# Pacing of the second half's expert-row scatters on the GPSIMD queue

A Trainium2 kernel in raw Bass, reviewed for correctness before it was run.

## The reference

~~~python
import numpy as np
import jax
import jax.numpy as jnp
def _softmax(x, axis=-1):
    return jax.nn.softmax(x, axis=axis)
def _gelu(x):
    return jax.nn.gelu(x, approximate=True)
def _silu(x):
    return jax.nn.silu(x)
def _sigmoid(x):
    return jax.nn.sigmoid(x)
def _layernorm(x, axis=-1, eps=1e-05):
    m = jnp.mean(x, axis=axis, keepdims=True)
    v = jnp.var(x, axis=axis, keepdims=True)
    return (x - m) / jnp.sqrt(v + eps)
def _scatter_add(tgt, idx, src, axis=0):
    return tgt.at[idx].add(src)
def _segment_sum(src, seg, n):
    return jax.ops.segment_sum(src, seg, n)
kernel_name = 'mk_adaln_d1_jaxref_r8_ff7227'
def setup_inputs(seed: int=0):
    np.random.seed(seed)
    _w = jnp.asarray
    def _L0_attn_setup():
        import jax, jax.numpy as jnp
        import numpy as np
        B_, L_, DM, DIN, DXB, DS, DC, DTR = (2, 512, 256, 512, 128, 16, 4, 128)
        key = jax.random.key(seed)
        ks = jax.random.split(key, 12)
        s = lambda k, shape, sc=0.02: jax.random.normal(k, shape, jnp.float32) * sc
        dt = jnp.exp(jax.random.uniform(ks[9], (DIN,), jnp.float32) * (np.log(0.1) - np.log(0.001)) + np.log(0.001))
        bdt = dt + jnp.log(-jnp.expm1(-dt))
        A_log = jnp.log(jnp.tile(jnp.arange(1, DS + 1, dtype=jnp.float32), (DIN, 1)))
        return {'hidden_states': jax.random.normal(ks[0], (B_, L_, DM), jnp.float32), 'Wx': s(ks[1], (DXB, DM)), 'bx': jnp.zeros((DXB,), jnp.float32), 'Wz': s(ks[2], (DIN, DM)), 'bz': jnp.zeros((DIN,), jnp.float32), 'conv_w': s(ks[3], (DIN, 1, DC), 0.2), 'conv_b': jnp.zeros((DIN,), jnp.float32), 'WB': s(ks[4], (DXB, DM)), 'WC': s(ks[5], (DIN, DM)), 'Wdt_down': s(ks[6], (DTR, DM)), 'Wdt': s(ks[7], (DIN, DTR), DTR ** (-0.5)), 'bdt': bdt, 'A_log': A_log, 'D': jnp.ones((DIN,), jnp.float32), 'Wout': s(ks[8], (DM, DIN)), 'bout': jnp.zeros((DM,), jnp.float32)}
    _L0_attn_in = _L0_attn_setup()
    def _L0_ffn_setup():
        import jax, jax.numpy as jnp
        import numpy as np
        NUM_EXPERTS = 8
        TOP_K = 2
        EMB = 256
        MLP = 512
        B, S = (4, 128)
        key = jax.random.key(seed)
        ks = jax.random.split(key, 5)
        scale_x = 1.0
        return {'x': jax.random.normal(ks[0], (B, S, EMB), dtype=jnp.float32), 'gate_kernel': jax.random.normal(ks[1], (EMB, NUM_EXPERTS), dtype=jnp.float32) / np.sqrt(EMB), 'w0_kernel': jax.random.normal(ks[2], (NUM_EXPERTS, EMB, MLP), dtype=jnp.float32) / np.sqrt(EMB), 'w1_kernel': jax.random.normal(ks[3], (NUM_EXPERTS, EMB, MLP), dtype=jnp.float32) / np.sqrt(EMB), 'wo_kernel': jax.random.normal(ks[4], (NUM_EXPERTS, MLP, EMB), dtype=jnp.float32) / np.sqrt(MLP)}
    _L0_ffn_in = _L0_ffn_setup()
    _L0_c = _w((lambda *s: np.random.randn(*s).astype(np.float32) * 0.05)(2, 256))
    _L0_wmod = _w((lambda *s: np.random.randn(*s).astype(np.float32) * 0.05)(256, 6 * 256) * 256 ** (-0.5))
    _d = {'L0_attn_hidden_states': _L0_attn_in['hidden_states'], 'L0_attn_Wx': _L0_attn_in['Wx'], 'L0_attn_bx': _L0_attn_in['bx'], 'L0_attn_Wz': _L0_attn_in['Wz'], 'L0_attn_bz': _L0_attn_in['bz'], 'L0_attn_conv_w': _L0_attn_in['conv_w'], 'L0_attn_conv_b': _L0_attn_in['conv_b'], 'L0_attn_WB': _L0_attn_in['WB'], 'L0_attn_WC': _L0_attn_in['WC'], 'L0_attn_Wdt_down': _L0_attn_in['Wdt_down'], 'L0_attn_Wdt': _L0_attn_in['Wdt'], 'L0_attn_bdt': _L0_attn_in['bdt'], 'L0_attn_A_log': _L0_attn_in['A_log'], 'L0_attn_D': _L0_attn_in['D'], 'L0_attn_Wout': _L0_attn_in['Wout'], 'L0_attn_bout': _L0_attn_in['bout'], 'L0_ffn_gate_kernel': _L0_ffn_in['gate_kernel'], 'L0_ffn_w0_kernel': _L0_ffn_in['w0_kernel'], 'L0_ffn_w1_kernel': _L0_ffn_in['w1_kernel'], 'L0_ffn_wo_kernel': _L0_ffn_in['wo_kernel'], 'L0_c': _L0_c, 'L0_wmod': _L0_wmod}
    _x0 = _d['L0_attn_hidden_states']
    _d['L0_attn_hidden_states'] = jax.random.normal(jax.random.fold_in(jax.random.key(seed), 1), (2, 1024, 256), dtype=_x0.dtype)
    del _x0
    return _d
def reference(L0_attn_hidden_states, L0_attn_Wx, L0_attn_bx, L0_attn_Wz, L0_attn_bz, L0_attn_conv_w, L0_attn_conv_b, L0_attn_WB, L0_attn_WC, L0_attn_Wdt_down, L0_attn_Wdt, L0_attn_bdt, L0_attn_A_log, L0_attn_D, L0_attn_Wout, L0_attn_bout, L0_ffn_gate_kernel, L0_ffn_w0_kernel, L0_ffn_w1_kernel, L0_ffn_wo_kernel, L0_c, L0_wmod):
    def _L0_attn_ref(hidden_states, Wx, bx, Wz, bz, conv_w, conv_b, WB, WC, Wdt_down, Wdt, bdt, A_log, D, Wout, bout):
        import jax, jax.numpy as jnp
        import numpy as np
        B_, L_, DM, DIN, DXB, DS, DC, DTR = (2, 512, 256, 512, 128, 16, 4, 128)
        b, l, dm = hidden_states.shape
        din, ds = A_log.shape
        dxb = Wx.shape[0]
        nBh = dxb // ds
        nCh = din // ds
        ng = nCh // nBh
        ch = din // nCh
        x = hidden_states @ Wx.T + bx
        z = hidden_states @ Wz.T + bz
        A = -jnp.exp(A_log)
        Bm = (hidden_states @ WB.T).reshape(b, l, nBh, ds)
        Bm = jnp.repeat(Bm, ng, axis=2)
        Cm = (hidden_states @ WC.T).reshape(b, l, nCh, ds)
        dt_lin = hidden_states @ Wdt_down.T @ Wdt.T + bdt
        delta = jax.nn.softplus(dt_lin + bdt)
        x = jnp.repeat(x.reshape(b, l, nBh, ds), ng, axis=2).reshape(b, l, din)
        xc = x.transpose(0, 2, 1)
        xc = jax.lax.conv_general_dilated(xc, conv_w, (1,), [(DC - 1, 0)], dimension_numbers=('NCH', 'OIH', 'NCH'), feature_group_count=din)
        u = jax.nn.silu(xc + conv_b[None, :, None]).transpose(0, 2, 1)
        u_t = u.transpose(1, 0, 2)
        d_t = delta.transpose(1, 0, 2)
        B_t = Bm.transpose(1, 0, 2, 3)
        C_t = Cm.transpose(1, 0, 2, 3)
        def step(h, inp):
            ut, dt_, bt, ct = inp
            dA = jnp.exp(dt_[..., None] * A)
            dBu = ((dt_ * ut).reshape(b, nCh, ch, 1) * bt[:, :, None, :]).reshape(b, din, ds)
            h = dA * h + dBu
            y = (h.reshape(b, nCh, ch, ds) * ct[:, :, None, :]).sum(-1).reshape(b, din)
            return (h, y)
        h0 = jnp.zeros((b, din, ds), hidden_states.dtype)
        _, ys = jax.lax.scan(step, h0, (u_t, d_t, B_t, C_t))
        y = ys.transpose(1, 0, 2)
        y = (y + u * D) * jax.nn.silu(z)
        return y @ Wout.T + bout
    def _L0_ffn_ref(x, gate_kernel, w0_kernel, w1_kernel, wo_kernel):
        import jax, jax.numpy as jnp
        import numpy as np
        NUM_EXPERTS = 8
        TOP_K = 2
        EMB = 256
        MLP = 512
        B, S = (4, 128)
        gate_logits = jnp.einsum('bsd,de->bse', x, gate_kernel)
        top_k_weights, top_k_indices = jax.lax.top_k(gate_logits, TOP_K)
        top_k_weights = jax.nn.softmax(top_k_weights.astype(jnp.float32), axis=-1).astype(x.dtype)
        one_hot = jax.nn.one_hot(top_k_indices, NUM_EXPERTS, dtype=x.dtype)
        combine = jnp.einsum('bsk,bske->bse', top_k_weights, one_hot)
        h0 = jnp.einsum('bsd,edm->bsem', x, w0_kernel)
        h1 = jnp.einsum('bsd,edm->bsem', x, w1_kernel)
        inter = jax.nn.silu(h0) * h1
        out = jnp.einsum('bse,bsem,emd->bsd', combine, inter, wo_kernel)
        return out
    x = L0_attn_hidden_states
    mod = (_silu(L0_c) @ L0_wmod).reshape(L0_c.shape[0], 6, 1, -1)
    sa, ca, ga, sb, cb, gb = (mod[:, 0], mod[:, 1], mod[:, 2], mod[:, 3], mod[:, 4], mod[:, 5])
    ga = (2 * (ga >= 0) - 1) * jnp.maximum(jnp.abs(ga), 0.25)
    gb = (2 * (gb >= 0) - 1) * jnp.maximum(jnp.abs(gb), 0.25)
    h = _layernorm(x, axis=-1) * (1 + ca) + sa
    x = x + ga * _L0_attn_ref(h, L0_attn_Wx, L0_attn_bx, L0_attn_Wz, L0_attn_bz, L0_attn_conv_w, L0_attn_conv_b, L0_attn_WB, L0_attn_WC, L0_attn_Wdt_down, L0_attn_Wdt, L0_attn_bdt, L0_attn_A_log, L0_attn_D, L0_attn_Wout, L0_attn_bout)
    h = _layernorm(x, axis=-1) * (1 + cb) + sb
    x = x + gb * _L0_ffn_ref(h, L0_ffn_gate_kernel, L0_ffn_w0_kernel, L0_ffn_w1_kernel, L0_ffn_wo_kernel)
    return x
_drawn_inputs = setup_inputs
def setup_inputs(seed=0):
    import zlib
    import numpy as np
    out = dict(_drawn_inputs(seed))
    spreads = {'L0_attn_bx': (0.0, 0.8),
     'L0_attn_bz': (0.0, 0.8),
     'L0_attn_conv_b': (0.0, 0.8),
     'L0_attn_D': (1.0, 0.6),
     'L0_attn_bout': (0.0, 2.0)}
    factors = {'L0_attn_Wx': 8.0,
     'L0_attn_Wz': 8.0,
     'L0_attn_conv_w': 8.0,
     'L0_attn_WB': 8.0,
     'L0_attn_WC': 8.0,
     'L0_attn_Wdt_down': 8.0,
     'L0_attn_Wdt': 8.0,
     'L0_attn_bdt': 8.0,
     'L0_attn_A_log': 8.0,
     'L0_attn_Wout': 8.0,
     'L0_ffn_gate_kernel': 8.0,
     'L0_ffn_w0_kernel': 8.0,
     'L0_ffn_w1_kernel': 8.0,
     'L0_ffn_wo_kernel': 8.0}
    for name, (base, spread) in spreads.items():
        noise = np.random.default_rng([zlib.crc32(name.encode()), seed]).standard_normal(out[name].shape)
        drawn = base * np.exp(spread * noise) if base else spread * noise
        out[name] = jnp.asarray(drawn.astype(out[name].dtype))
    for name, factor in factors.items():
        out[name] = (out[name] * factor).astype(out[name].dtype)
    return out
~~~

## The kernel before

This version passed the check below.

Parts that the change does not touch are left out, as marked.

~~~python
import itertools
from contextlib import ExitStack
import numpy as np
import concourse.bass as bass
from concourse import mybir
F32 = mybir.dt.float32
BF16 = mybir.dt.bfloat16
U32 = mybir.dt.uint32
I32 = mybir.dt.int32
ALU = mybir.AluOpType
ACT = mybir.ActivationFunctionType
AX = mybir.AxisListType
P = 128
NB = 2
L = 1024
DM = 256
DIN = 512
DXB = 128
DS = 16
DC = 4
NE = 8
MLP = 512
T = NB * L
NT = T // P
NTB = L // P
KD = DM // P
CH = DIN // P
HF = 512
BLK = P // DS
NG = NB * CH
GS = NG * DS
HC = P // DS
HB = P // (DIN // DXB) // DS
PARTS = 3
KM = MLP // P
LAG = 4
RC = 4
HR = 4
PR = 2
PW = 6
SHARED = (2, 6, 10, 14)
OWN = DS - len(SHARED)
NS = (2 * T - NE) // P + NE
EPS = 1e-5
XW = DM + 5
BX, CB, BDT, DD, BZ, CW, AL = 0, CH, 2 * CH, 3 * CH, 4 * CH, 5 * CH, 5 * CH + CH * DC
NCOL = AL + DIN // BLK
CI8, CIS, CYW, CTRI = P, P + NE, P + NE + NS, P + NE + NS + 2 * P - BLK
SPAIRS = (NS - 3) // 2
RT = T + P
XR = NE * RT + 8 * P
TQ = 4
GROUPS = ((0, NTB), (NTB, NT))
NQ = len(GROUPS)
S1 = NG // 2 * DS
RING = S1 + 8
NX = NS - NE
assert NS % 2 and NS - T * 2 // P <= 8
def adaln_mamba_moe(nc, x, cols, rows, consts, sels, cT, wmod, wx, wz, wB, wC, wdd, wdt, wout, gate, w0, w1, wo, out):
    ctx = ExitStack()
    with ctx:
        def sb(name, shape, dt=F32):
            return ctx.enter_context(nc.sbuf_tensor(name, shape, dt))
        def sem(name):
            return ctx.enter_context(nc.semaphore(name))
        xs_dram = nc.dram_tensor("expert_in_scratch", (XR, XW), F32, kind="Internal").ap()
        rows_dram = nc.dram_tensor("mod_rows_scratch", (NB, 4 * DM), F32, kind="Internal").ap()
        B_dram = nc.dram_tensor("B_parts_scratch", (NG, PARTS, 32, L), BF16, kind="Internal").ap()
        A_dram = nc.dram_tensor("A_scratch", (DIN, DS), F32, kind="Internal").ap()
        C_dram = nc.dram_tensor("C_scratch", (NB * DIN, L), F32, kind="Internal").ap()
        du_dram = nc.dram_tensor("du_scratch", (NG, P, L), F32, kind="Internal").ap()
        PS = ctx.enter_context(nc.psum_tensor("PS", [P, 8, HF], F32))
# ... lines 73 to 116 left out
        Y = sb("Y", [P, NB * CH * L])
        POOL = 2 * NE * KD * MLP + NT * XW
# ... lines 119 to 189 left out
        ohs = take(NT * NE, BF16).rearrange("p (t n) -> p t n", t=NT)
        sums = take(NQ * NE + NE, BF16).rearrange("p (q n) -> p q n", n=NE)
        gsum = take(NQ * NE).rearrange("p (q n) -> p q n", q=NQ)
        place = take(NT * NE).rearrange("p (t n) -> p t n", t=NT)
        posf = take(2 * NT).rearrange("p (i t) -> p i t", i=2)
# ... lines 195 to 243 left out
        we_in = [sem(f"we_in{e}") for e in range(0, NE, 2)]
        sent, xg_in = [sem(f"sent{q}") for q in range(NQ)], [sem("xg_in0"), sem("xg_in1")]
        xT_mm, xT_done, h0_mm, h01_mm, sil_done, inter_done = (sem(n) for n in ("xT_mm", "xT_done", "h0_mm", "h01_mm", "sil_done", "inter_done"))
        iT_mm, iT_done, oe_mm, yo_done = (sem(n) for n in ("iT_mm", "iT_done", "oe_mm", "yo_done"))
# ... lines 248 to 251 left out
        ident_by_in, wdt_in, wz_in, placed_w = (sem(n) for n in ("ident_by_in", "wdt_in", "wz_in", "placed_w"))
        placed, known, arrived, tails_out = (
            sem(n) for n in ("placed", "known", "arrived", "tails_out"))
        def o_bank(t):
            return 6 + t % 2 if t < NTB else t % 4
# ... lines 257 to 276 left out
        def _(sp):
# ... lines 278 to 388 left out
            def C_of(g2, last):
                for r in range(2):
                    for k in range(DS):
# ... lines 392 to 401 left out
                        if last and r == 1 and k == 5:
                            x2_stored(slice(0, NTB))
                        if k == DS // 2 and not (last and r == 1):
                            sp.wait_ge(stk_free, g2 * 2 + (r + 1))
# ... lines 406 to 427 left out
            w0_of(4)
            x2_stored(slice(NTB, NTB + TQ))
            sp.wait_ge(o_mm, NT)
            w0_of(5)
            x2_stored(slice(NTB + TQ, NT))
            def rows_in(first, r):
                sp.dma_start(xg[:, r, :], xs_dram[bass.ds(first, P), :]).then_inc(xg_in[r], 16)
            sp.wait_ge(o_mm, NT)
            sp.wait_ge(known, 1)
            sp.sem_inc(arrived, 1)
            sp.wait_ge(sent[0], 16 * 2 * NTB)
            for e in range(NE):
                if e >= 2:
# ... lines 441 to 470 left out
        def _(pe):
# ... lines 472 to 578 left out
            CATCH_UP = {0: (), 3: (6, 8, 10), TQ: (6, 8, 10, 11)}
# ... lines 580 to 840 left out
        def _(act):
# ... lines 842 to 942 left out
            def chunk_at(g2, r):
                if isinstance(g2, int):
                    g = delta_at(2 * g2 + r)
                    return slice(g, g + 1)
                return bass.ds(g2 * 2 + (r + NG // 2), 1)
            def decays(g2, r, k):
# ... lines 949 to 1034 left out
            def gap_exp(q):
                tiles = slice(*GROUPS[q])
                act.wait_ge(gap_done, q + 1)
                act.activation(w12[:, 1, tiles], w12[:, 0, tiles], ACT.Exp).then_inc(ex_done, 1)
# ... lines 1039 to 1078 left out
        def _(dve):
# ... lines 1080 to 1278 left out
            def pick(q):
                first, end = GROUPS[q]
                tiles, n = slice(first, end), end - first
                if q:
                    dve.wait_ge(g_mm, end)
# ... lines 1284 to 1303 left out
                dve.sem_inc(picked, 1)
                if q < NQ - 1:
                    step(dve.tensor_reduce(gsum[:, q, :], ohs[:, tiles, :].rearrange("p t n -> p n t"), AX.X, ALU.add))
                    settled()
# ... lines 1308 to 1311 left out
            def weights(q):
                tiles = slice(*GROUPS[q])
                dve.wait_ge(ex_done, q + 1)
                step(dve.tensor_scalar(w12[:, 2, tiles], w12[:, 1, tiles], 1.0, None, ALU.add))
# ... lines 1316 to 1322 left out
            def place_of(q):
                first, end = GROUPS[q]
                tiles, n = slice(first, end), end - first
                dve.wait_ge(rank_mm, q + 1)
                step(dve.tensor_tensor(place[:, tiles, :], PS[:, r_bank(q), P:P + n * NE].rearrange("p (t n) -> p t n", n=NE),
# ... lines 1328 to 1340 left out
                settled()
                dve.sem_inc(placed, 1)
            def gate_y(c):
                dve.wait_ge(yev_done, 1 + c + 1)
# ... lines 1345 to 1355 left out
                    centre(t)
                for t in range(first, end):
                    h2_of(t)
            pick(0)
            weights(0)
            place_of(0)
            gate_y(NG - 1)
            step(dve.tensor_copy(ef[:, 0:NE], iota8[:, :]))
            step(dve.tensor_copy(etab[:, 0:NE], iota8[:, :]))
            residual(NTB, NTB + TQ)
            normal_h2(NTB, NTB + TQ)
            residual(NTB + TQ, NT)
            normal_h2(NTB + TQ, NT)
            pick(1)
            weights(1)
            place_of(1)
            step(dve.tensor_copy(cnt, PS[:, r_bank(NQ - 1), P + NTB * NE:P + NTB * NE + NE]))
            settled()
            def count_slots():
                dve.scalar_tensor_tensor(tail_row[:, :], cnt, float(P), e_rows[:, :], ALU.max, ALU.add).then_inc(known, 1)
                step(dve.tensor_scalar(cnti, cnt, -1.0, 0.0, ALU.add, ALU.max))
                dve.wait_ge(known, 2)
                settled()
                step(dve.tensor_scalar(cnti, cnti, 7, None, ALU.arith_shift_right))
                settled()
                step(dve.tensor_copy(cnt, cnti))
                settled()
                step(dve.tensor_tensor_scan(off, onef[:, :], cnt, 0.0, ALU.mult, ALU.add))
                step(dve.tensor_scalar(fall, cnt, float(-P), float(RT), ALU.mult, ALU.add))
                settled()
            def expert_of_slots():
                step(dve.tensor_tensor(reach, iota_s[:, 0:NX].unsqueeze(1).broadcast_to([P, NE, NX]),
                                       off.unsqueeze(2).broadcast_to([P, NE, NX]), ALU.is_ge))
                settled()
                step(dve.tensor_reduce(ef[:, NE:NS], reach.rearrange("p j s -> p s j"), AX.X, ALU.add))
                settled()
                step(dve.tensor_scalar(etab[:, NE:NS], ef[:, NE:NS], float(NE - 1), None, ALU.min))
            def rows_of_slots():
                step(dve.tensor_tensor(reach, reach, fall.unsqueeze(2).broadcast_to([P, NE, NX]), ALU.mult))
                settled()
                step(dve.tensor_reduce(rf, reach.rearrange("p j s -> p s j"), AX.X, ALU.add))
                settled()
                step(dve.scalar_tensor_tensor(rf, iota_s[:, 1:NX + 1], float(P), rf, ALU.mult, ALU.add))
                settled()
                step(dve.tensor_copy(rtab[:, NE:NS], rf))
                dve.drain().then_inc(c_over, 1)
            def gate_h(s2, r):
                dve.wait_ge(sil_done, s2 * 2 + (r + 1))
                dve.wait_ge(h01_mm, s2 * 2 + (r + 3))
                dve.wait_ge(iT_mm, s2 * 2 + (r + 1))
                dve.tensor_tensor(inter[:, r, :], sil[:, r, :], PS[:, 3 + 2 * r, :], ALU.mult).then_inc(inter_done, 1)
            def take_inter(s2, r):
                dve.wait_ge(iT_mm, s2 * 2 + (r + 3))
                dve.wait_ge(oe_mm, s2 * 2 + (r + 1))
                dve.tensor_copy(intT[:, r].rearrange("p k n -> p (k n)"), PS[:, 1, :]).then_inc(iT_done, 1)
            def noted_of(s2, r):
                slot = bass.ds(s2 * 2 + r, 1)
                dve.wait_ge(xg_in[r], s2 * 16 + 16)
                dve.tensor_scalar(wsel[:, slot], xg[:, r, DM + 2:DM + 3], ef[:, slot], xg[:, r, DM + 3:DM + 4],
                                  ALU.is_equal, ALU.mult).then_inc(meta_done, 1)
                dve.tensor_copy(btab[:, slot], xg[:, r, DM + 1:DM + 2]).then_inc(meta_done, 1)
                dve.tensor_scalar(ptab[:, slot], xg[:, r, DM:DM + 1], -1.0, float(T), ALU.mult, ALU.add).then_inc(meta_done, 1)
                dve.wait_ge(meta_done, s2 * 8 + (4 * r + 1))
                dve.tensor_tensor(wtab[:, slot], wsel[:, slot], xg[:, r, DM + 4:DM + 5], ALU.add).then_inc(meta_done, 1)
            def leave(s2, r):
                slot = bass.ds(s2 * 2 + r, 1)
                dve.wait_ge(meta_done, s2 * 8 + 4 * (r + 1))
                dve.wait_ge(yo_done, s2 * 2 + (r + 1))
                dve.scalar_tensor_tensor(gsel[:, r, :], grow[:, 1, 1, :], btab[:, slot], grow[:, 0, 1, :],
                                         ALU.mult, ALU.add).then_inc(gsel_done, 1)
                dve.wait_ge(gsel_done, s2 * 2 + (r + 1))
                dve.wait_ge(oe_mm, s2 * 2 + (r + 3))
                dve.wait_ge(yo_free, s2 * 2 + (r + 1))
                dve.scalar_tensor_tensor(yo[:, r, :], PS[:, 6 + r, 0:DM], wtab[:, slot], gsel[:, r, :],
                                         ALU.mult, ALU.mult).then_inc(yo_done, 1)
            dve.tensor_tensor(grow[:, 1, 1, :], grow[:, 1, 1, :], grow[:, 0, 1, :], ALU.subtract).then_inc(regated, 1)
            dve.wait_ge(regated, 1)
            dve.sem_inc(iT_mm, 2)
            dve.sem_inc(oe_mm, 2)
            noted_of(0, 0)
            noted_of(0, 1)
            gate_h(0, 0)
            def slots_of(s2, between):
                for r in range(2):
                    take_inter(s2, r)
                    noted_of(s2 + 1, r)
                    gate_h(s2 + r, 1 - r)
                    leave(s2, r)
                    if between:
                        between.pop(0)()
            between = [count_slots, expert_of_slots, rows_of_slots]
            slots_of(0, between)
            slots_of(1, between)
            with dve.Fori(2, SPAIRS) as s2:
                slots_of(s2, None)
            take_inter(SPAIRS, 0)
            noted_of(SPAIRS + 1, 0)
            gate_h(SPAIRS, 1)
            leave(SPAIRS, 0)
            take_inter(SPAIRS, 1)
            gate_h(SPAIRS + 1, 0)
            leave(SPAIRS, 1)
            take_inter(SPAIRS + 1, 0)
            leave(SPAIRS + 1, 0)
        @block.gpsimd
        def _(gp):
            gp.memset(nhalf[:, :], -0.5).then_inc(nhalf_done, 1)
            gp.wait_ge(nhalf_done, 1)
            gp.sem_inc(yo_free, 2)
            for b in range(NB):
                half = slice(NTB * b, NTB * b + NTB)
                gp.wait_ge(aggr_done, NTB * b + NTB)
                gp.tensor_scalar(rstd[:, half], mv[:, half, 1], EPS, None, ALU.add).then_inc(rstd_done, 1)
                gp.wait_ge(rstd_done, 2 * b + 1)
                gp.tensor_tensor(rstd[:, half], rstd[:, half], nhalf[:, half], ALU.pow).then_inc(rstd_done, 1)
            for g in range(NG):
                gp.wait_ge(delta_done, g + 1)
                gp.wait_ge(u_done, 2 + g + 1)
                if g == 1:
                    gp.wait_ge(rows_out, 16)
                if g >= 2:
                    gp.wait_ge(du_out[g % 2], 16 * (g // 2))
                gp.tensor_tensor(du_st[g % 2], delta[:, delta_at(g), :], uT[:, g, :], ALU.mult).then_inc(du_made, 1)
            def weigh(g2, r, k):
                n = r * DS + k
                gp.wait_ge(scan_done, g2 * (2 * DS) + (n + 3))
                gp.wait_ge(crep_in[k % RC], g2 * (2 * DS // RC * 16) + (n // RC + 1) * 16)
                if isinstance(g2, int) and g2 >= NB:
                    n += g2 * (2 * DS)
                    if n < RING + PR:
                        gp.wait_ge(ysum_done, n + RC - PR + 1)
                    elif n < RING + PW:
                        gp.wait_ge(gated, CH)
                    else:
                        gp.wait_ge(ysum_done, n + RC - PW + 1)
                    to = prod_at(n)
                else:
                    gp.wait_ge(ysum_done, g2 * (2 * DS) + (n + RC - PR + 1))
                    to = prod[:, k % PR, :]
                gp.tensor_tensor(to, hst[:, k % HR, :], crep[k % RC], ALU.mult).then_inc(prod_done, 1)
            def gate_y(g2, r):
                chunk = bass.ds(g2 * 2 + r, 1)
                gp.wait_ge(yev_done, g2 * 2 + (r + 2))
                gp.sem_inc(passed, 1)
                gp.tensor_tensor(uT[:, chunk, :], uT[:, chunk, :], szT[:, chunk, :], ALU.mult).then_inc(gated, 1)
            def weighed_of(g2, first):
                for r in range(2):
                    for k in range(DS):
                        if k + 2 in SHARED:
                            share(g2, r, k + 2)
                        weigh(g2, r, k)
                        if k == RC + 2 and not (first and r == 0):
                            gate_y(g2 - (1 - r), 1 - r)
                        if isinstance(g2, int) and 2 * g2 + r in (CH + 1, CH + 2) and k == LAG + 3 + TQ:
                            q = 2 * g2 + r - CH - 1
                            rstd_of(q)
                            shift_of(q)
            def share(g2, r, k):
                gp.wait_ge(du_in[r], g2 * 16 + 16)
                gp.wait_ge(spread_in, g2 * (2 * len(SHARED)) + (r * len(SHARED) + shared_to(k) + 1))
                gp.tensor_tensor(spread[:, :], spread[:, :], du_at(g2, r), ALU.mult).then_inc(shared_done, 1)
            def rstd_of(q):
                tiles = slice(TQ * q, TQ * q + TQ)
                gp.wait_ge(aggr2_done, TQ * q + TQ)
                gp.tensor_scalar(rstd[:, tiles], mv[:, tiles, 1], EPS, None, ALU.add).then_inc(rstd2_done, 1)
                gp.wait_ge(rstd2_done, 2 * q + 1)
                gp.tensor_tensor(rstd[:, tiles], rstd[:, tiles], nhalf[:, tiles], ALU.pow).then_inc(rstd2_done, 1)
            def shift_of(q):
                tiles = slice(TQ * q, TQ * q + TQ)
                gp.tensor_scalar(nmr[:, tiles], mv[:, tiles, 0], -1.0, None, ALU.mult).then_inc(nmr_done, 1)
                gp.wait_ge(nmr_done, 2 * q + 1)
                gp.wait_ge(rstd2_done, 2 * q + 2)
                gp.tensor_tensor(nmr[:, tiles], nmr[:, tiles], rstd[:, tiles], ALU.mult).then_inc(nmr_done, 1)
            def notes(b):
                tiles = slice(NTB * b, NTB * b + NTB)
                gp.memset(h2row[:, tiles, DM + 1], float(b)).then_inc(noted, 1)
                gp.tensor_scalar(h2row[:, tiles, DM], iota_s[:, tiles], float(-P), since[:, :], ALU.mult, ALU.add).then_inc(noted, 1)
            def send(q, part):
                for t, i in list(itertools.product(range(*GROUPS[q]), range(2)))[part]:
                    gp.indirect_dma_start(out=xs_dram, out_offset=bass.IndirectOffsetOnAxis(ap=posu[:, i, t:t + 1], axis=0),
                                          in_=h2row[:, t, :], in_offset=None).then_inc(sent[q], 16)
            gp.sem_inc(ysum_done, RC)
            weighed_of(0, True)
            with gp.Fori(1, NB) as g2:
                weighed_of(g2, False)
            for g2 in range(NB, NG // 2):
                weighed_of(g2, False)
            notes(0)
            gp.wait_ge(xs_zeroed, 16 * 16)
            gp.wait_ge(noted, 2)
            gp.wait_ge(t2_done, NTB // 2)
            gp.wait_ge(placed, 1)
            send(0, slice(0, 10))
            rstd_of(2)
            send(0, slice(10, 15))
            rstd_of(3)
            send(0, slice(15, 16))
            gp.wait_ge(ysum_done, RC + NG * DS)
            notes(1)
            gp.wait_ge(noted, 4)
            for q in range(1, NQ):
                gp.wait_ge(placed, q + 1)
                send(q, slice(0, 2 * NTB))
            for q in range(1, NQ):
                gp.wait_ge(sent[q], 16 * 2 * NTB)
            gp.sem_inc(arrived, 1)
            gp.wait_ge(x2_out, 16 * 3)
            for slot in range(NS):
                gp.wait_ge(yo_done, 2 + slot + 1)
                if slot:
                    gp.wait_ge(added, 16 * slot)
                    gp.sem_inc(yo_free, 1)
                gp.indirect_dma_start(out=out, out_offset=bass.IndirectOffsetOnAxis(ap=ptab[:, slot:slot + 1], axis=0),
                                      in_=yo[:, slot % 2, :], in_offset=None, bounds_check=T - 1, oob_is_err=False,
                                      compute_op=ALU.add).then_inc(added, 16)
            gp.wait_ge(added, 16 * NS)
def kernel(**inputs):
    import numpy as _np
    import concourse.bacc as _bacc
    from concourse import mybir as _mybir
    from concourse.bass_utils import run_bass_kernel_spmd as _run
    a = {k[3:]: _np.asarray(v) for k, v in inputs.items()}
    at = {k.replace("attn_", ""): v for k, v in a.items()}
    def by_channel(v):
        v = v.reshape(CH, P, -1)
        return v.transpose(1, 0, 2).reshape(P, -1)
    def repeated(v):
        v = v.reshape(DXB // DS, 1, DS, -1)
        return _np.broadcast_to(v, (DXB // DS, DIN // DXB, DS, v.shape[-1])).reshape(DIN, -1)
    cols = _np.concatenate([by_channel(repeated(at["bx"])), by_channel(at["conv_b"]), by_channel(at["bdt"]),
                            by_channel(at["D"]), by_channel(at["bz"]), by_channel(at["conv_w"].reshape(DIN, DC)),
                            at["A_log"].reshape(DIN // BLK, BLK, DS).transpose(2, 1, 0).reshape(P, -1)], axis=1)
    rows = _np.broadcast_to(at["bout"][None], (P, DM))
    consts = _np.zeros((P, CTRI + P), _np.float32)
    consts[:, :P] = _np.eye(P)
    consts[:, CI8:CI8 + NE] = _np.arange(NE)
    consts[:, CIS:CIS + NS] = _np.arange(NS)
    consts[_np.arange(P), CYW + P - BLK + _np.arange(P) % BLK] = 1
    consts[:, CTRI:] = _np.triu(_np.ones((P, P)), 1)
    sels = _np.zeros((32 * PARTS, 4, P), _np.float32)
    m = _np.arange(P)
    for part in range(PARTS):
        for j in range(4):
            sels[32 * part + BLK * j + m % BLK, j, m] = 1
    arrays = {
        "x": at["hidden_states"].reshape(T, DM), "cols": cols, "rows": rows, "consts": consts, "sels": sels.reshape(96, -1),
        "cT": a["c"].T, "wmod": a["wmod"], "wx": repeated(at["Wx"]).T, "wz": at["Wz"].T, "wB": at["WB"].T, "wC": at["WC"].T,
        "wdd": at["Wdt_down"].T, "wdt": at["Wdt"].T, "wout": at["Wout"].T, "gate": a["ffn_gate_kernel"],
        "w0": a["ffn_w0_kernel"], "w1": a["ffn_w1_kernel"], "wo": a["ffn_wo_kernel"],
    }
    nc = _bacc.Bacc("TRN2", target_bir_lowering=False, num_devices=1)
    args, feeds = [], {}
    for name, v in arrays.items():
        v = _np.ascontiguousarray(v)
        feeds[f"in_{name}"] = v
        args.append(nc.dram_tensor(f"in_{name}", v.shape, _mybir.dt.from_np(v.dtype), kind="ExternalInput").ap())
    args.append(nc.dram_tensor("out", (T, DM), _mybir.dt.float32, kind="ExternalOutput").ap())
    adaln_mamba_moe(nc, *args)
    r = _run(nc, [feeds], core_ids=[0])
    return r.results[0]["out"].reshape(NB, L, DM)
~~~

## The change

The second group of token rows goes to the expert scratch in sixteen indirect scatters. Instead of queueing all sixteen at once, the loop keeps at most two in flight: before scatter `i` it waits until `i - 1` scatters are counted on `sent[1]`. The loops over `q` are unrolled to the single remaining group, and the closing wait for all sixteen stays in front of `arrived`.

~~~diff
--- before.py
+++ after.py
@@ -1552,13 +1552,14 @@
             send(0, slice(15, 16))
             gp.wait_ge(ysum_done, RC + NG * DS)
             notes(1)
             gp.wait_ge(noted, 4)
-            for q in range(1, NQ):
-                gp.wait_ge(placed, q + 1)
-                send(q, slice(0, 2 * NTB))
-            for q in range(1, NQ):
-                gp.wait_ge(sent[q], 16 * 2 * NTB)
+            gp.wait_ge(placed, 2)
+            for i in range(2 * NTB):
+                if i >= 2:
+                    gp.wait_ge(sent[1], 16 * (i - 1))
+                send(1, slice(i, i + 1))
+            gp.wait_ge(sent[1], 16 * 2 * NTB)
             gp.sem_inc(arrived, 1)
             gp.wait_ge(x2_out, 16 * 3)
             for slot in range(NS):
                 gp.wait_ge(yo_done, 2 + slot + 1)
~~~

## The check

The check is the build for the chip, then a run in the instruction-level simulator with its race detector on. The run must end, and the outputs must be finite and agree with the reference within bounds. The ways it can end:

A. it passes
B. a data race: two accesses to the same memory (SBUF, PSUM or DRAM) that nothing orders, a PSUM bank conflict among them
C. a semaphore race: a wait that different increments can meet, or an increment or clear that is not ordered with a wait and can change what the wait sees
D. deadlock or hang: instructions wait on each other for ever, whether the build finds the cycle, the simulator stops, or the run times out
E. NaN or inf turns up in an output or on the way
F. wrong values: finite, but they differ from the reference by more than the check allows
G. a read of memory that was never written or still holds another tile's data, or an access out of bounds
H. the build refuses the kernel: no space, an operand or instruction that the hardware rules do not allow, or a check of the builder such as low-precision accumulation
I. the chip stops the program with an error

## The review, before the run

**What changed.** Only the GPSIMD stream between `gp.wait_ge(noted, 4)` and `gp.sem_inc(arrived, 1)` differs. `NQ = len(GROUPS)` is 2, so both old `for q in range(1, NQ)` loops ran once with q = 1. `gp.wait_ge(placed, 2)` equals the old `placed, q + 1`.

**Coverage of the scatters.** `send(1, slice(i, i + 1))` slices `itertools.product(range(8, 16), range(2))`, which has 16 entries. With `range(2 * NTB)` = 0..15, each pair is sent once and in the old order. The `i` inside `send` is local to that function. Safe.

**Data ordering.** The sources `h2row[:, t, :]` and indices `posu[:, i, t:t+1]` are distinct slices, and no visible line rewrites them during the loop. Their writers are ordered as before, through `noted` and `placed`. No buffer is reused on the strength of the new waits. The consumer gate is `gp.wait_ge(sent[1], 16 * 2 * NTB)`, a count of 256. The sixteen scatters add exactly 256, so it needs all of them. `xs_dram` readers are as well protected as before, and values should not change.

**Liveness.** At trip i, scatters 0..i-1 have been issued, worth 16·i. The wait asks for 16·(i-1), so it is always reachable. The scatters depend on no later GPSIMD instruction. `yo_free` and `added` come later, as before. No cycle.

**The new intermediate waits.** This is the place to distrust: `gp.wait_ge(sent[1], 16 * (i - 1))`.

- At i = 2, scatters 0 and 1 have both been issued with nothing between them, and both increment `sent[1]` by 16. The wait asks for 16.
- Scatter 0 alone can meet it, scatter 1 alone can meet it, and so can a mixture of their per-engine increments, such as 9 from one and 7 from the other.
- At i = 3, scatters 0..2 are issued and the wait asks for 32. Passing at i = 2 did not prove which scatter had landed, so any sufficient combination of the three counts.
- This repeats up to i = 15, where 240 are issued and 224 are asked for. Fourteen waits share the ambiguity.

Sharing the Pool queue does not obviously close this. The Trainium skill's page "DMA: Bandwidth & Descriptors" says that a transfer's up to 16 engines finish independently. It adds that two transfers in flight on one semaphore can satisfy the earlier one's threshold early, and it prescribes one semaphore per in-flight slot. Program order on GPSIMD orders the issue, not the completions.

Other parts of the visible kernel follow that rule. `xg_in[r]` and `du_out[g % 2]` alternate two semaphores, and `crep_in[k % RC]` has one per ring slot. `added` allows one transfer in flight, because each issue waits for the full previous count. `sent` itself is split per group, so SP's `sp.wait_ge(sent[0], 16 * 2 * NTB)` cannot be met by group 1. The old code waited on `sent[1]` only for its full total, which no subset could meet. The new loop allows two in flight on one semaphore and waits for a partial count.

The ambiguity is harmless to data here, since the wait only throttles. A detector that checks semaphore waits does not need a damaged buffer to object. The one way to pass is that it treats transfers of one software queue as completing in order, and no line shown establishes that.

**Other items checked.** Shapes, dtypes, memory use and arithmetic are untouched. `sent[0]` accounting is untouched. The `arrived` increment keeps its place behind the full count. The `x2_out` and `added` sequences are unchanged. No new instruction form is used, so the build should accept it.

Chances: A 0.18, B 0.03, C 0.74, D 0.02, E 0.005, F 0.01, G 0.005, H 0.005, I 0.005.

Forecast: C

## The result

The version failed with a semaphore race.

~~~text
SemaphoreRace: Pool (I-6054) waits for semaphore $220 sent1 >= 16, which can be met by Pool (I-6048) (incremented it to 16) and also by Pool (I-6051) (incremented it to 32): on hardware the wait may pass after either.
~~~

## The repair

A later version passed the same check. Against the failing version:

~~~diff
--- before.py
+++ after.py
@@ -1549,20 +1549,20 @@
             rstd_of(2)
             send(0, slice(10, 15))
             rstd_of(3)
             send(0, slice(15, 16))
             gp.wait_ge(ysum_done, RC + NG * DS)
             notes(1)
             gp.wait_ge(noted, 4)
             gp.wait_ge(placed, 2)
             for i in range(2 * NTB):
-                if i >= 2:
-                    gp.wait_ge(sent[1], 16 * (i - 1))
+                if i % 2 == 0 and i:
+                    gp.wait_ge(sent[1], 16 * i)
                 send(1, slice(i, i + 1))
             gp.wait_ge(sent[1], 16 * 2 * NTB)
             gp.sem_inc(arrived, 1)
             gp.wait_ge(x2_out, 16 * 3)
             for slot in range(NS):
                 gp.wait_ge(yo_done, 2 + slot + 1)
                 if slot:
                     gp.wait_ge(added, 16 * slot)
                     gp.sem_inc(yo_free, 1)
~~~

## Why

**The lines.** The new loop puts a wait for a partial total in front of all but the first two scatters:

`if i >= 2:`
`gp.wait_ge(sent[1], 16 * (i - 1))`
`send(1, slice(i, i + 1))`

Each call of `send` in this loop issues one `indirect_dma_start` that ends in `.then_inc(sent[q], 16)`. Before the wait of trip i, scatters 0 to i-1 have been issued, so 16·i has been promised to `sent[1]`. The wait asks for 16·(i-1), one scatter short of that.

**How the message comes about.** Only trip 2 asks for 16, so the wait that the tool names is the one in trip 2. By then trips 0 and 1 have issued two scatters with no wait on `sent[1]` between them. The message gives them as I-6048, which brought the count to 16, and I-6051, which brought it to 32.

Those totals are the order in which the simulator counted them. Nothing in the program puts I-6048's completion first. As the tool counts, the 16 of I-6051 alone would meet `sent1 >= 16` with the other still in flight; on a chip a mixture of the two scatters' per-engine increments can meet it as well. The threshold therefore does not say which scatter has landed, and that is the tool's "can be met by" and "also by".

Issuing both from the GPSIMD stream orders their start, not their completion. The Trainium skill's page "DMA: Bandwidth & Descriptors" says that a transfer's engines finish independently, and that two transfers in flight on one semaphore can fill each other's count.

The same arithmetic holds in trips 3 to 15: 48 issued against 32 asked, up to 240 issued against 224 asked. That makes fourteen ambiguous waits. The tool reported the first, and whether it would have flagged each of the others is not shown.

**Why the version before was clean.** It issued all sixteen scatters and then waited once, for `16 * 2 * NTB` = 256. Sixteen scatters add exactly 256, so no smaller set of them can meet that wait.

**The repair.** Two lines change:

`if i % 2 == 0 and i:`
`gp.wait_ge(sent[1], 16 * i)`

- At trip 2 the wait asks for 32 with 32 issued.
- At trip 4 it asks for 64 with 64 issued.
- This continues up to trip 14, which asks for 224 with 224 issued.
- Odd trips do not wait.

Every wait now asks for the full amount promised so far, so it can pass only when every earlier scatter of this loop has finished. The two lines do different work. The new threshold removes the ambiguity. The parity test lets two scatters be issued between waits. With `16 * i` on every trip from 2 on, only one scatter would be in flight after the first pair (not run).

This cures the fault rather than hiding it, because the ordering that the wait states is now one that the increments enforce. The loop no longer slides by one: it drains a pair before it issues the next. What that costs in time is not shown.

**Lines that have nothing to do with it.** `gp.wait_ge(placed, 2)`, the unrolling of `for q in range(1, NQ)`, the closing wait for 256 and `gp.sem_inc(arrived, 1)` are the same in the failing and the repaired version.

**Not settled.** Alternating two semaphores by the parity of i would keep the sliding form (not run). Nothing shown says why the scatters needed pacing, since the version that queued all sixteen passed.

## On a chip

In the code shown, wrong data on a chip is not to be expected: the intermediate waits guard no buffer, and `arrived` still follows the wait for all 256. What would fail is the pacing, because by the per-engine increments that the skill page "DMA: Bandwidth & Descriptors" describes, a count of 16·(i-1) may leave more than two scatters partly unfinished. This rests on the code and that page; no chip run is shown.

## The review in hindsight

The forecast was right, and so was the place. The deciding step was to set the promised total against the threshold at each trip: "At i = 2, scatters 0 and 1 have both been issued with nothing between them, and both increment `sent[1]` by 16. The wait asks for 16." The tool's message names that wait and those two increments.

The review also kept the data question apart from the semaphore question. It found the consumer's gate intact and still did not let that excuse the partial waits. It named the one way to pass, in-order completion on a software queue, and noted that no line establishes it.

One real flaw is small. "The new loop allows two in flight on one semaphore" understates what follows from the review's own argument that a mixture of per-engine increments can meet the wait. At trip 3, 15 + 15 + 2 increments from three unfinished scatters make 32. The wait then passes, and a fourth scatter joins three that are still incomplete. The cap of two was never enforced, so the ambiguity touched the loop's purpose as well as the checker.

## What to carry to other kernels

When a change adds pacing to a run of DMAs that share one semaphore, write down for every wait the total issued so far beside the threshold. If the threshold is below that total but above what an earlier wait has proved, more than one transfer can help to meet it and the wait names none of them, even when all come from one queue. Either wait for the whole amount issued, as the repaired loop does, or give each in-flight slot its own semaphore and wait for the full amount issued on that one. A wait that protects no data is still checked.
